# A change to a kernel

A Trainium2 kernel in Tile for eight cores. Each change is traced through the code before it is run; then its result is given, and at the end why.

## The inputs

From the reference program:

~~~python
kernel_name = 'mk_audio_tower_d1_tok_audfeat1024_r4_9bf7d6'
~~~

The reference program's inputs, by name, type and shape, before any split over the cores:

~~~text
x: bfloat16 [16, 256, 256]
L0_tok_W: bfloat16 [512, 256]
L0_tok_b: bfloat16 [256]
L0_attn_Wq: bfloat16 [1024, 256]
L0_attn_Wk: bfloat16 [1024, 256]
L0_attn_Wv: bfloat16 [1024, 256]
L0_attn_Wo: bfloat16 [256, 1024]
L0_attn_bo: bfloat16 [256]
L0_ffn_router_w: bfloat16 [256, 8]
L0_ffn_w1: bfloat16 [8, 256, 256]
L0_ffn_w2: bfloat16 [8, 256, 256]
L0_ffn_shared_gate_up: bfloat16 [256, 512]
L0_ffn_shared_down: bfloat16 [256, 256]
L0_ffn_shared_gate_w: bfloat16 [256, 1]
~~~

## The kernel

This version passes the check below.

~~~python
import contextlib
import concourse.bass as bass
from concourse import mybir
from concourse.libnrt import PhysicalAddress, get_dma_mask_from_physical, logical_to_physical_core_id
from concourse.masks import make_identity
F32 = mybir.dt.float32
BF16 = mybir.dt.bfloat16
U32 = mybir.dt.uint32
I32 = mybir.dt.int32
ACT = mybir.ActivationFunctionType
ALU = mybir.AluOpType
ET = mybir.EngineType
AX = mybir.AxisListType
P = 128
def input_shard_spec():
    return {"x": (("core_a", "core_b", "hbm"), None, None)}
def kernel(tc, ins, outs):
    nc = tc.nc
    out = outs[0]
    x = ins["x"]
    with contextlib.ExitStack() as st:
        cp = st.enter_context(tc.sbuf_pool(name="const", bufs=1))
        wk = st.enter_context(tc.sbuf_pool(name="work", bufs=3))
        dr = st.enter_context(tc.tile_pool(name="dr", bufs=1, space=bass.MemoryType.DRAM))
        pS = st.enter_context(tc.psum_pool(name="psS", bufs=2))
        pM = st.enter_context(tc.psum_pool(name="psM", bufs=4))
        xT = cp.tile([P, 2, 512], BF16, name="xT")
        tw = cp.tile([P, 4, 256], BF16, name="tw")
        tb = cp.tile([P, 256], BF16, name="tb")
        nc.sync.dma_start_transpose(out=xT[:, :, 0:256], in_=x[0])
        twr = ins["L0_tok_W"].rearrange("(k p) e -> p k e", p=P)
        nc.scalar.dma_start(out=tw[:, 2:4], in_=twr[:, 2:4])
        nc.scalar.dma_start(out=tb[:], in_=ins["L0_tok_b"][None, :].to_broadcast([P, 256]))
        nc.sync.dma_start(out=tw[:, 0:2], in_=twr[:, 0:2])
        nc.sync.dma_start_transpose(out=xT[:, :, 256:512], in_=x[1])
        wT = {w: cp.tile([P, 2, 1024], BF16, name=w + "T") for w in ("Wq", "Wk", "Wv")}
        woT = cp.tile([P, 8, 256], BF16, name="woT")
        for hf in range(2):
            for w in ("Wq", "Wk", "Wv"):
                nc.sync.dma_start_transpose(out=wT[w][:, :, 512 * hf:512 * hf + 512], in_=ins["L0_attn_" + w][512 * hf:512 * hf + 512, :])
        bo = cp.tile([P, 256], BF16, name="bo")
        nc.sync.dma_start(out=bo[:], in_=ins["L0_attn_bo"][None, :].to_broadcast([P, 256]))
        nc.sync.dma_start_transpose(out=woT[:], in_=ins["L0_attn_Wo"][:, :])
        rw = cp.tile([P, 2, 9], BF16, name="rw")
        nc.sync.dma_start(out=rw[:, :, 0:8], in_=ins["L0_ffn_router_w"].rearrange("(k p) e -> p k e", p=P))
        nc.sync.dma_start(out=rw[:, :, 8:9], in_=ins["L0_ffn_shared_gate_w"].rearrange("(k p) e -> p k e", p=P))
        w1 = cp.tile([P, 8, 2, 256], BF16, name="w1")
        w2 = cp.tile([P, 8, 2, 256], BF16, name="w2")
        for hf in range(2):
            sl = slice(4 * hf, 4 * hf + 4)
            nc.sync.dma_start(out=w1[:, sl], in_=ins["L0_ffn_w1"][sl].rearrange("e (k p) f -> p e k f", p=P))
            nc.sync.dma_start(out=w2[:, sl], in_=ins["L0_ffn_w2"][sl].rearrange("e (k p) f -> p e k f", p=P))
        sgu = cp.tile([P, 2, 512], BF16, name="sgu")
        nc.sync.dma_start(out=sgu[:], in_=ins["L0_ffn_shared_gate_up"].rearrange("(k p) f -> p k f", p=P))
        sd = cp.tile([P, 2, 256], BF16, name="sd")
        nc.sync.dma_start(out=sd[:], in_=ins["L0_ffn_shared_down"].rearrange("(k p) f -> p k f", p=P))
        warm = cp.tile([P, 512], BF16, name="warm")
        nc.vector.memset(warm[:], 0.0)
        ones = cp.tile([P, 1], BF16, name="ones")
        nc.vector.memset(ones[:], 1.0)
        tiny = cp.tile([P, 1], BF16, name="tiny")
        nhalf = cp.tile([P, 2], F32, name="nhalf")
        nc.vector.memset(nhalf[:], -0.5)
        keep = cp.tile([P, 1], F32, name="keep")
        nc.vector.memset(keep[:], 1.0)
        nc.vector.memset(keep[0:1, :], 0.0)
        ident = cp.tile([P, P], BF16, name="ident")
        make_identity(nc, ident[:])
        iota = cp.tile([P, 8], F32, name="iota")
        for e in range(8):
            nc.gpsimd.memset(iota[:, e:e + 1], float(e))
        V = cp.tile([P, 4, 16, 65], BF16, name="V")
        nc.gpsimd.memset(V[:, :, :, 64:65], 1.0)
        for t in (0, 2):
            nc.gpsimd.memset(V[0:1, t, :, 64:65], 0.0)
        combb = cp.tile([P, 2, 9, 2], BF16, name="combb")
        recv = cp.tile([P, 7, 4, 256], BF16, name="recv")
        def mm(o, l, r, s, e, **kw):
            return nc.tensor.matmul(o, l, r, start=s, stop=e, **kw)
        h = cp.tile([P, 4, 256], F32, name="h")
        hb = cp.tile([P, 4, 256], F32, name="hb")
        h2 = cp.tile([P, 4, 256], F32, name="h2")
        xnT = cp.tile([P, 2, 512], BF16, name="xnT")
        xn2T = cp.tile([P, 2, 512], BF16, name="xn2T")
        oS = cp.tile([P, 4, 1024], BF16, name="oS")
        oT = cp.tile([P, 8, 512], BF16, name="oT")
        den = cp.tile([P, 2, 8, 2, 2], F32, name="den")
        cb = cp.tile([P, 2, 9, 256], BF16, name="cb")
        mine = cp.tile([P, 4, 256], BF16, name="mine")
        def warmup(n):
            pw = pM.tile([P, 512], F32, name="pw", tag="m")
            for _ in range(n):
                mm(pw[:], warm[:, 0:P], warm[:], True, True)
        def token_proj(b, between=None):
            pr = pM.tile([P, 256], F32, name="pr", tag="m")
            for k in range(2):
                mm(pr[:], xT[:, k, b * 256:b * 256 + 1].to_broadcast([P, P]), tw[:, 2 + k, :], k == 0, k == 1)
            if between:
                between()
            rb = wk.tile([P, 256], BF16, name="rb", bufs=2)
            nc.vector.tensor_tensor(rb[:], pr[:], tb[:], op=ALU.add)
            pp = [pM.tile([P, 256], F32, name="pp", tag="m") for j in range(2)]
            for j in range(2):
                t = 2 * b + j
                for k in range(2):
                    mm(pp[j][:], xT[:, k, t * P:(t + 1) * P], tw[:, k, :], k == 0, False)
            for j in range(2):
                mm(pp[j][:], ident[:], rb[:], False, True)
                nc.scalar.activation(h[:, 2 * b + j, :], pp[j][:], ACT.Gelu)
        lnst = {}
        def bn(src, key, b, js=(0, 1)):
            if (key, b) not in lnst:
                lnst[key, b] = wk.tile([P, 2, 6], F32, name="stt")
            for j in js:
                nc.vector.bn_stats(lnst[key, b][:, j, :], src[:, 2 * b + j, :])
        def ln_stats(src, key, b):
            if (key, b) not in lnst:
                bn(src, key, b)
            stt = lnst[key, b]
            mv = wk.tile([P, 2, 2], F32, name="mv")
            ve = wk.tile([P, 2], F32, name="ve")
            rs = wk.tile([P, 2], F32, name="rs")
            for j in range(2):
                nc.vector.bn_aggr(mv[:, j, :], stt[:, j, :])
            nc.vector.tensor_scalar_add(ve[:], mv[:, :, 1], 1e-5)
            nc.gpsimd.tensor_tensor(rs[:], ve[:], nhalf[:], op=ALU.pow)
            lnst[key, b] = mv, rs
        def ln_norm(src, key, b):
            mv, rs = lnst[key, b]
            xn = wk.tile([P, 2, 256], BF16, name="xn")
            for j in range(2):
                nc.vector.tensor_scalar(xn[:, j, :], src[:, 2 * b + j, :], mv[:, j, 0:1], rs[:, j:j + 1], op0=ALU.subtract, op1=ALU.mult)
            lnst[key, b] = xn
        def ln_transpose(dstT, key, b, eng):
            xn = lnst.pop((key, b))
            pt = pM.tile([P, 2, 256], BF16, name="pt", tag="m")
            for j in range(2):
                for k in range(2):
                    nc.tensor.transpose(pt[:, k, j * P:(j + 1) * P], xn[:, j, k * P:(k + 1) * P], ident[:])
            copy(eng, dstT[:, :, b * 256:(b + 1) * 256], pt[:])
        def copy(eng, o, i):
            if eng == "v":
                nc.vector.tensor_copy(o, i)
            else:
                nc.scalar.copy(o, i)
        def v_proj(t, n):
            pv = pM.tile([P, 8, 64], F32, name="pv", tag="m")
            for k in range(2):
                mm(pv[:], xnT[:, k, t * P:(t + 1) * P], wT["Wv"][:, k, n * 512:(n + 1) * 512], k == 0, k == 1)
            dst = V[:, t, 8 * n:8 * n + 8, 0:64]
            if t % 2 == 0:
                nc.scalar.mul(dst, pv[:], keep[:, 0:1])
            else:
                nc.scalar.copy(dst, pv[:])
        qk = {}
        pqs = {}
        def qk_proj(u):
            b, p = divmod(u, 8)
            pq = pM.tile([P, 2, 256], F32, name="pq", tag="m")
            for i, w in enumerate(("Wq", "Wk")):
                for k in range(2):
                    mm(pq[:, i, :], wT[w][:, k, p * P:(p + 1) * P], xnT[:, k, b * 256:(b + 1) * 256], k == 0, k == 1)
            pqs[u] = pq
        def qk_copy(u):
            qk[u] = wk.tile([P, 2, 256], BF16, name="qk", bufs=5)
            pq = pqs.pop(u)
            if u == 0:
                nc.vector.tensor_copy(qk[u][:, 0], pq[:, 0])
                nc.scalar.copy(qk[u][:, 1], pq[:, 1])
            else:
                nc.vector.tensor_copy(qk[u][:], pq[:])
        pe = {}
        def scores(u):
            ps = pS.tile([P, 2, 2, 256], F32, name="ps", tag="s")
            t = qk.pop(u)
            for kt in range(2):
                for hh in range(2):
                    r = slice(64 * hh, 64 * hh + 64)
                    mm(ps[:, hh, kt, :], t[r, 1, kt * P:(kt + 1) * P], t[r, 0, :], True, True)
            pe[u] = wk.tile([P, 2, 2, 256], BF16, name="pe", bufs=3)
            nc.scalar.activation(pe[u][:], ps[:], ACT.Exp, scale=0.125)
        def safe_attention(b):
            toks = slice(b * 256, b * 256 + 256)
            Vf = V[:].rearrange("p t h d -> p t (h d)")
            with tc.For_i(0, 8, 1) as p:
                pq = pM.tile([P, 2, 256], F32, name="pq", tag="m")
                for i, w in enumerate(("Wq", "Wk")):
                    for k in range(2):
                        mm(pq[:, i, :], wT[w][:, k, bass.ds(p * P, P)], xnT[:, k, toks], k == 0, k == 1)
                t = wk.tile([P, 2, 256], BF16, name="qks", bufs=1)
                nc.vector.tensor_copy(t[:], pq[:])
                ps = pS.tile([P, 2, 2, 256], F32, name="ps", tag="s")
                for qt in range(2):
                    for hh in range(2):
                        r = slice(64 * hh, 64 * hh + 64)
                        mm(ps[:, hh, qt, :], t[r, 0, qt * P:(qt + 1) * P], t[r, 1, :], True, True)
                mx = wk.tile([P, 2, 2], F32, name="mx", bufs=1)
                nc.vector.reduce_max(mx[:], ps[:, :, :, 1:256], axis=AX.X)
                nc.vector.tensor_scalar_mul(mx[:], mx[:], -0.125)
                pr = wk.tile([P, 2, 2, 256], BF16, name="prs", bufs=1)
                for hh in range(2):
                    for qt in range(2):
                        nc.scalar.activation(pr[:, hh, qt, :], ps[:, hh, qt, :], ACT.Exp, bias=mx[:, hh, qt:qt + 1], scale=0.125)
                nc.vector.memset(pr[:, :, :, 0:1], 0.0)
                pt = pM.tile([P, 2, 2, 256], BF16, name="ptp", tag="m")
                for hh in range(2):
                    for qt in range(2):
                        for kt in range(2):
                            nc.tensor.transpose(pt[:, hh, kt, qt * P:(qt + 1) * P], pr[:, hh, qt, kt * P:(kt + 1) * P], ident[:])
                pp = wk.tile([P, 2, 2, 256], BF16, name="pps", bufs=1)
                nc.vector.tensor_copy(pp[:], pt[:])
                po = pM.tile([P, 2, 2, 65], F32, name="po", tag="m")
                for qt in range(2):
                    for hh in range(2):
                        for kt in range(2):
                            mm(po[:, qt, hh, :], pp[:, hh, kt, qt * P:(qt + 1) * P], Vf[:, 2 * b + kt, bass.ds(p * 130 + hh * 65, 65)], kt == 0, kt == 1)
                dn = wk.tile([P, 2, 2], F32, name="dns", bufs=1)
                nc.vector.tensor_scalar_add(dn[:], po[:, :, :, 64], 1e-10)
                nc.vector.reciprocal(dn[:], dn[:])
                ob = wk.tile([P, 2, 2, 64], BF16, name="obs", bufs=1)
                nc.vector.tensor_tensor(ob[:], po[:, :, :, 0:64], dn[:].unsqueeze(3).to_broadcast([P, 2, 2, 64]), op=ALU.mult)
                pto = pM.tile([P, 256], BF16, name="pto", tag="m")
                for j in range(2):
                    nc.tensor.transpose(pto[:, j * P:(j + 1) * P], ob[:, j].rearrange("p h d -> p (h d)"), ident[:])
                nc.vector.tensor_copy(oT[:, bass.ds(p, 1), toks].rearrange("p o t -> p (o t)"), pto[:])
        pos = {}
        def attend(u):
            b, p = divmod(u, 8)
            pp = pe.pop(u)
            po = pM.tile([P, 2, 2, 65], F32, name="po", tag="m")
            for qt in range(2):
                for hh in range(2):
                    for kt in range(2):
                        mm(po[:, qt, hh, :], pp[:, hh, kt, qt * P:(qt + 1) * P], V[:, 2 * b + kt, 2 * p + hh, :], kt == 0, kt == 1)
            pos[u] = po
        def attend_den(u):
            b, p = divmod(u, 8)
            nc.vector.tensor_scalar_add(den[:, b, p], pos[u][:, :, :, 64], 1e-10)
        rcs = {}
        def attend_rec(u):
            b, p = divmod(u, 8)
            rcs[u] = wk.tile([P, 2, 2], F32, name="rc")
            nc.vector.reciprocal(rcs[u][:], den[:, b, p])
        def attend_norm(u):
            b, p = divmod(u, 8)
            ov = oS[:, 2 * b:2 * b + 2, p * P:(p + 1) * P].rearrange("p t (h d) -> p t h d", h=2)
            nc.vector.tensor_tensor(ov, pos.pop(u)[:, :, :, 0:64], rcs.pop(u)[:].unsqueeze(3).to_broadcast([P, 2, 2, 64]), op=ALU.mult)
        def o_transpose(u, eng):
            b, p = divmod(u, 8)
            pto = pM.tile([P, 256], BF16, name="pto", tag="m")
            for j in range(2):
                nc.tensor.transpose(pto[:, j * P:(j + 1) * P], oS[:, 2 * b + j, p * P:(p + 1) * P], ident[:])
            copy(eng, oT[:, p, b * 256:(b + 1) * 256], pto[:])
        def wo_proj(b, j):
            py = pM.tile([P, 256], F32, name="py", tag="m")
            t = 2 * b + j
            for p in range(8):
                mm(py[:], oT[:, p, t * P:(t + 1) * P], woT[:, p, :], p == 0, p == 7)
            nc.vector.tensor_tensor(h2[:, t, :], py[:], hb[:, t, :], op=ALU.add)
        rt = {}
        def router_logits(b):
            pl = pM.tile([P, 2, 9], F32, name="pl", tag="m")
            for j in range(2):
                t = 2 * b + j
                for k in range(2):
                    mm(pl[:, j, :], xn2T[:, k, t * P:(t + 1) * P], rw[:, k, :], k == 0, k == 1)
            lg = wk.tile([P, 2, 9], F32, name="lg")
            nc.vector.tensor_copy(lg[:], pl[:])
            rt[b] = [lg]
        def router_top(b):
            lg = rt[b][0]
            top = wk.tile([P, 2, 8], F32, name="top")
            idx = wk.tile([P, 2, 8], U32, name="idx")
            for j in range(2):
                nc.vector.max(out=top[:, j, :], in_=lg[:, j, 0:8])
            for j in range(2):
                nc.vector.max_index(idx[:, j, :], top[:, j, :], lg[:, j, 0:8])
            nc.vector.tensor_tensor(lg[:, :, 0:8], lg[:, :, 0:8], top[:, :, 0:1].to_broadcast([P, 2, 8]), op=ALU.subtract)
            rt[b] = [lg, idx]
        def router_tanh(b):
            lg, idx = rt[b]
            th = wk.tile([P, 2, 9], F32, name="thr")
            nc.scalar.activation(th[:], lg[:], ACT.Tanh, scale=0.5)
            rt[b] = [th, idx]
        def router_mask(b):
            th, idx = rt[b]
            idf = wk.tile([P, 2, 2], F32, name="idf")
            m1 = wk.tile([P, 2, 8], F32, name="m1")
            m2 = wk.tile([P, 2, 8], F32, name="m2")
            rt[b] = [th, m1]
            ib = iota[:].unsqueeze(1).to_broadcast([P, 2, 8])
            nc.vector.tensor_copy(idf[:], idx[:, :, 0:2])
            yield
            nc.vector.tensor_tensor(m1[:], ib, idf[:, :, 0:1].to_broadcast([P, 2, 8]), op=ALU.is_equal)
            nc.vector.tensor_tensor(m2[:], ib, idf[:, :, 1:2].to_broadcast([P, 2, 8]), op=ALU.is_equal)
            yield
            nc.vector.tensor_tensor(m1[:], m1[:], m2[:], op=ALU.add)
        def router_rest(b):
            th, m1 = rt[b]
            ex = wk.tile([P, 2, 8], F32, name="ex")
            sm = wk.tile([P, 2], F32, name="sm")
            rsm = wk.tile([P, 2], F32, name="rsm")
            nc.vector.tensor_scalar(ex[:], th[:, :, 0:8], -1.0, 1.0, op0=ALU.mult, op1=ALU.add)
            yield
            nc.vector.reciprocal(ex[:], ex[:])
            yield
            nc.vector.scalar_tensor_tensor(ex[:], th[:, :, 0:8], 1.0, ex[:], op0=ALU.add, op1=ALU.mult)
            yield
            nc.vector.reduce_sum(sm[:], ex[:], axis=AX.X)
            yield
            nc.vector.tensor_tensor(m1[:], m1[:], ex[:], op=ALU.mult)
            yield
            nc.vector.reciprocal(rsm[:], sm[:])
            yield
            nc.vector.tensor_scalar(combb[:, b, 8, :].unsqueeze(2), th[:, :, 8:9], 0.5, 0.5, op0=ALU.mult, op1=ALU.add)
            yield
            nc.vector.tensor_tensor(combb[:, b, 0:8, :].rearrange("p e j -> p j e"), m1[:], rsm[:].unsqueeze(2).to_broadcast([P, 2, 8]), op=ALU.mult)
        def steps(g, n=99):
            for _ in range(n):
                if next(g, "end") == "end":
                    break
        def router_spread(b):
            cd = dr.tile([18, P], BF16, name="cd%d" % b, tag="cd%d" % b)
            with nc.allow_non_contiguous_dma(reason="2304 combine weights, transposed on their way to DRAM"):
                nc.sync.dma_start(out=cd[:].rearrange("x p -> p x"), in_=combb[:, b].rearrange("p e j -> p (e j)"))
            cf = cd[:].rearrange("(e j) p -> e (j p)", j=2)
            for lo, hi in ((0, 4), (4, 9)):
                nc.sync.dma_start(out=cb[:, b, lo:hi], in_=cf[lo:hi].unsqueeze(0).to_broadcast([P, hi - lo, 256]))
        acc = {}
        pgs = {}
        hss = {}
        def moe_hidden(b, j):
            toks = slice(b * 256, b * 256 + 256)
            ps = pS.tile([P, 2, 2, 256], F32, name="ps", tag="s")
            for i in range(2):
                for f in range(2):
                    for k in range(2):
                        lw = w1[:, 2 * j + i, k, f * P:(f + 1) * P] if j < 4 else sgu[:, k, i * 256 + f * P:i * 256 + (f + 1) * P]
                        mm(ps[:, i, f, :], lw, xn2T[:, k, toks], k == 0, k == 1)
            if (b, j) not in hss:
                hss[b, j] = wk.tile([P, 2, 2, 256], BF16, name="hs", bufs=10)
            hs = hss[b, j]
            n = 2 if j < 4 else 1
            nc.scalar.activation(hs[:, 0:n], ps[:, 0:n], ACT.Silu)
            if j == 4:
                pgs[b] = ps
        def moe_gate(b):
            hs = hss[b, 4]
            nc.vector.tensor_tensor(hs[:, 0], hs[:, 0], pgs.pop(b)[:, 1], op=ALU.mult)
        def moe_scale(b, j, half=None):
            hs = hss[b, j]
            for i in (half,) if half is not None else range(2 if j < 4 else 1):
                nc.vector.tensor_tensor(hs[:, i], hs[:, i], cb[:, b, 2 * j + i:2 * j + i + 1, :].to_broadcast([P, 2, 256]), op=ALU.mult)
        def moe_out(b, j, t, last):
            hs = hss[b, j]
            first = (b, t) not in acc
            if first:
                acc[b, t] = pM.tile([P, 256], F32, name="acc", tag="m")
            n = 2 if j < 4 else 1
            for i in range(n):
                for f in range(2):
                    r2 = w2[:, 2 * j + i, f, :] if j < 4 else sd[:, f, :]
                    mm(acc[b, t][:], hs[:, i, f, t * P:(t + 1) * P], r2, first and i == 0 and f == 0, last and i == n - 1 and f == 1)
        def finish(b, t):
            nc.vector.tensor_tensor(mine[:, 2 * b + t, :], acc[b, t][:], h2[:, 2 * b + t, :], op=ALU.add)
        st.enter_context(tc.manual_schedule(engines={ET.PE, ET.Activation, ET.DVE, ET.Pool, ET.SP}))
        warmup(6)
        token_proj(0)
        bn(h, "a", 0)
        ln_stats(h, "a", 0)
        token_proj(1)
        nc.scalar.activation(tiny[:], ones[:], ACT.Exp)
        warmup(4)
        ln_norm(h, "a", 0)
        ln_transpose(xnT, "a", 0, "v")
        qk_proj(0)
        qk_copy(0)
        v_proj(0, 0)
        bn(h, "a", 1)
        qk_proj(1)
        qk_copy(1)
        ln_stats(h, "a", 1)
        scores(0)
        v_proj(1, 0)
        qk_proj(2)
        qk_copy(2)
        for t in range(4):
            nc.gpsimd.tensor_tensor(hb[:, t, :], h[:, t, :], bo[:], op=ALU.add)
        for s in range(7):
            nc.gpsimd.memset(recv[:, s], 0.0)
        cc = st.enter_context(tc.collective(replica_groups=[list(range(8))], shared_outs=[recv[:]], sems=3))
        late = {0: [lambda: ln_norm(h, "a", 1)], 1: [lambda: v_proj(0, 1)], 2: [lambda: ln_transpose(xnT, "a", 1, "v")], 3: [lambda: v_proj(1, 1)], 5: [lambda: v_proj(2, 0)], 6: [lambda: v_proj(3, 0)],
                9: [lambda: wo_proj(0, 0), lambda: bn(h2, "b", 0, (0,)), lambda: wo_proj(0, 1), lambda: bn(h2, "b", 0, (1,)), lambda: ln_stats(h2, "b", 0)],
                10: [lambda: v_proj(2, 1), lambda: ln_norm(h2, "b", 0)],
                11: [lambda: v_proj(3, 1), lambda: ln_transpose(xn2T, "b", 0, "a")],
                12: [lambda: router_logits(0), lambda: router_top(0)]}
        g1 = wk.tile([P, 64], F32, name="g1", bufs=1)
        g2 = wk.tile([P, 64], F32, name="g2", bufs=1)
        cnt = wk.tile([P, 1], F32, name="cnt", bufs=1)
        cntb = wk.tile([P, 1], BF16, name="cntb", bufs=1)
        flag = wk.tile([1, 1], I32, name="flag", bufs=1)
        dall = den[:].rearrange("p a b c d -> p (a b c d)")
        rest = None
        def project(u):
            if u < 16:
                qk_proj(u)
                qk_copy(u)
        for u in range(16):
            if u < 2:
                scores(u + 1)
            elif u % 2 == 0:
                if u < 14:
                    scores(u + 1)
                    scores(u + 2)
            else:
                project(u + 3)
            attend(u)
            if u == 13:
                router_tanh(0)
                rest = router_mask(0)
            if u == 14:
                steps(rest)
                rest = router_rest(0)
            attend_den(u)
            if rest:
                steps(rest, 1)
            attend_rec(u)
            if u == 15:
                nc.vector.tensor_scalar(g1[:], dall, 1e-2, None, op0=ALU.is_ge)
            if rest:
                steps(rest, 1)
            attend_norm(u)
            if u < 2 or u % 2 == 0:
                project(u + 3)
            if u == 13:
                scores(15)
            for f in late.get(u, ()):
                f()
            if u == 14:
                moe_hidden(0, 0)
                steps(rest, 2)
            if 0 < u < 15:
                o_transpose(u - 1, "v" if u < 9 else "a")
        def send(i, ts):
            for arm in tc.SwitchCoreId([ET.Pool], n=512):
                r = arm.logical % 8
                if r == 0:
                    if i == 0:
                        cc.wait_entry_barrier(synchronizes=[recv[:]])
                    total = 0
                    for s in range(1, 8):
                        sp = logical_to_physical_core_id(arm.logical + s, arm.node_id_4)
                        total += bin(get_dma_mask_from_physical(sp, arm.pa.phys)).count("1")
                    cc.wait_inc(cc.sems[i], total, acquire=[recv[:, :, ts, :]])
                else:
                    dp = logical_to_physical_core_id(arm.logical - r, arm.node_id_4)
                    pa = PhysicalAddress.from_phys(dp, node_id=arm.node_id_4)
                    cc.remote_dma(recv[:, r - 1, ts, :], mine[:, ts, :], remote_sem=cc.sems[i], pid=pa.pnc, routing_id=pa.rid, dma_engine_mask=get_dma_mask_from_physical(arm.pa.phys, dp))
        ot = out.rearrange("(r b) n d -> n r b d", b=2)
        def store(b, j):
            for lo, hi in (((127, 255),) if j else ((15, 127), (0, 15))):
                s = slice(0, 128) if j else slice(lo + 1, hi + 1)
                nc.sync.dma_start(out=ot[lo:hi, 0, b, :], in_=mine[s, 2 * b + j, :])
            for lo, hi in (((127, 255),) if j else ((15, 127), (0, 15))):
                s = slice(0, 128) if j else slice(lo + 1, hi + 1)
                nc.sync.dma_start(out=ot[lo:hi, 1:8, b, :], in_=recv[s, :, 2 * b + j, :])
        nc.vector.scalar_tensor_tensor(g2[:], dall, 1e30, g1[:], op0=ALU.is_le, op1=ALU.mult)
        steps(rest, 1)
        nc.vector.reduce_sum(cnt[:], g2[:], axis=AX.X)
        steps(rest, 1)
        nc.vector.tensor_copy(cntb[:], cnt[:])
        steps(rest)
        router_spread(0)
        moe_hidden(0, 1)
        o_transpose(14, "v")
        pf = pM.tile([1, 1], F32, name="pf", tag="m")
        mm(pf[:], cntb[:], ones[:], True, True)
        nc.vector.tensor_copy(flag[:], pf[:])
        o_transpose(15, "v")
        moe_hidden(0, 2)
        good = nc.values_load(flag[0:1, 0:1], min_val=0, max_val=8192)
        with tc.If(good < 8192):
            for b in range(2):
                safe_attention(b)
            for j in range(2):
                wo_proj(0, j)
            ln_stats(h2, "b", 0)
            ln_norm(h2, "b", 0)
            ln_transpose(xn2T, "b", 0, "a")
            router_logits(0)
            router_top(0)
            router_tanh(0)
            steps(router_mask(0))
            steps(router_rest(0))
            router_spread(0)
            for j in range(3):
                moe_hidden(0, j)
        wo_proj(1, 0)
        bn(h2, "b", 1, (0,))
        wo_proj(1, 1)
        bn(h2, "b", 1, (1,))
        ln_stats(h2, "b", 1)
        moe_hidden(0, 3)
        moe_hidden(0, 4)
        moe_scale(0, 0)
        ln_norm(h2, "b", 1)
        moe_scale(0, 1)
        moe_out(0, 0, 0, False)
        moe_out(0, 0, 1, False)
        ln_transpose(xn2T, "b", 1, "v")
        moe_scale(0, 2, 0)
        moe_out(0, 1, 0, False)
        router_logits(1)
        moe_scale(0, 2, 1)
        router_top(1)
        router_tanh(1)
        rest = router_mask(1)
        steps(rest, 2)
        moe_gate(0)
        steps(rest)
        rest = router_rest(1)
        moe_out(0, 1, 1, False)
        steps(rest)
        router_spread(1)
        moe_out(0, 2, 0, False)
        moe_out(0, 2, 1, False)
        moe_hidden(1, 4)
        moe_scale(0, 3)
        moe_hidden(1, 0)
        moe_out(0, 3, 0, False)
        moe_out(0, 3, 1, False)
        moe_scale(0, 4)
        moe_gate(1)
        for t in range(2):
            moe_out(0, 4, t, True)
            finish(0, t)
        send(0, slice(0, 2))
        store(0, 1)
        store(0, 0)
        moe_hidden(1, 1)
        moe_hidden(1, 2)
        moe_hidden(1, 3)
        for j in range(5):
            moe_scale(1, j)
        for t in range(2):
            for j in range(5):
                moe_out(1, j, t, j == 4)
            finish(1, t)
            send(1 + t, slice(2 + t, 3 + t))
            store(1, t)
~~~

## The check

Each version is built for the chip and then run in the instruction-level simulator with its race detector on. The run must end, and the outputs must be finite and agree with the reference within bounds. A version can fail by a data race, a semaphore race, a deadlock, NaN or inf, wrong values, a read of memory that it has not written, or a refusal by the build. The simulator fills memory that was never written with NaN and refuses most reads of bytes that still belong to an earlier tile. Tile gives a tile its slot at its first write; tiles of one tag take their slots in the order in which the code first writes them, while other ready work may be reordered; a deadlock over slots is found when the kernel is built.

## Change 1, to the kernel above

~~~diff
--- before.py
+++ after.py
@@ -108,31 +108,29 @@
                 mm(pp[j][:], ident[:], rb[:], False, True)
                 nc.scalar.activation(h[:, 2 * b + j, :], pp[j][:], ACT.Gelu)
         lnst = {}
+        xns = {}
+        def ln_tiles(key, b):
+            if (key, b) not in lnst:
+                lnst[key, b] = [cp.tile([P, 2, n], F32, name="ln%s%d%d" % (key, b, i)) for i, n in enumerate((6, 2, 1, 1))]
+            return lnst[key, b]
         def bn(src, key, b, js=(0, 1)):
-            if (key, b) not in lnst:
-                lnst[key, b] = wk.tile([P, 2, 6], F32, name="stt")
+            stt = ln_tiles(key, b)[0]
             for j in js:
-                nc.vector.bn_stats(lnst[key, b][:, j, :], src[:, 2 * b + j, :])
-        def ln_stats(src, key, b):
-            if (key, b) not in lnst:
-                bn(src, key, b)
-            stt = lnst[key, b]
-            mv = wk.tile([P, 2, 2], F32, name="mv")
-            ve = wk.tile([P, 2], F32, name="ve")
-            rs = wk.tile([P, 2], F32, name="rs")
+                nc.vector.bn_stats(stt[:, j, :], src[:, 2 * b + j, :])
+        def ln_stats(key, b):
+            stt, mv, ve, rs = ln_tiles(key, b)
             for j in range(2):
                 nc.vector.bn_aggr(mv[:, j, :], stt[:, j, :])
-            nc.vector.tensor_scalar_add(ve[:], mv[:, :, 1], 1e-5)
-            nc.gpsimd.tensor_tensor(rs[:], ve[:], nhalf[:], op=ALU.pow)
-            lnst[key, b] = mv, rs
+            nc.vector.tensor_scalar_add(ve[:, :, 0], mv[:, :, 1], 1e-5)
+            nc.gpsimd.tensor_tensor(rs[:, :, 0], ve[:, :, 0], nhalf[:], op=ALU.pow)
         def ln_norm(src, key, b):
-            mv, rs = lnst[key, b]
+            _, mv, _, rs = ln_tiles(key, b)
             xn = wk.tile([P, 2, 256], BF16, name="xn")
             for j in range(2):
-                nc.vector.tensor_scalar(xn[:, j, :], src[:, 2 * b + j, :], mv[:, j, 0:1], rs[:, j:j + 1], op0=ALU.subtract, op1=ALU.mult)
-            lnst[key, b] = xn
+                nc.vector.tensor_scalar(xn[:, j, :], src[:, 2 * b + j, :], mv[:, j, 0:1], rs[:, j, :], op0=ALU.subtract, op1=ALU.mult)
+            xns[key, b] = xn
         def ln_transpose(dstT, key, b, eng):
-            xn = lnst.pop((key, b))
+            xn = xns.pop((key, b))
             pt = pM.tile([P, 2, 256], BF16, name="pt", tag="m")
             for j in range(2):
                 for k in range(2):
@@ -251,12 +249,19 @@
             for j in range(2):
                 nc.tensor.transpose(pto[:, j * P:(j + 1) * P], oS[:, 2 * b + j, p * P:(p + 1) * P], ident[:])
             copy(eng, oT[:, p, b * 256:(b + 1) * 256], pto[:])
-        def wo_proj(b, j):
-            py = pM.tile([P, 256], F32, name="py", tag="m")
+        pys = {}
+        def wo_mm(b, j):
+            if (b, j) not in pys:
+                pys[b, j] = pM.tile([P, 256], F32, name="py", tag="m")
             t = 2 * b + j
             for p in range(8):
-                mm(py[:], oT[:, p, t * P:(t + 1) * P], woT[:, p, :], p == 0, p == 7)
-            nc.vector.tensor_tensor(h2[:, t, :], py[:], hb[:, t, :], op=ALU.add)
+                mm(pys[b, j][:], oT[:, p, t * P:(t + 1) * P], woT[:, p, :], p == 0, p == 7)
+        def wo_add(b, j):
+            t = 2 * b + j
+            nc.vector.tensor_tensor(h2[:, t, :], pys.pop((b, j))[:], hb[:, t, :], op=ALU.add)
+        def wo_proj(b, j):
+            wo_mm(b, j)
+            wo_add(b, j)
         rt = {}
         def router_logits(b):
             pl = pM.tile([P, 2, 9], F32, name="pl", tag="m")
@@ -367,7 +372,7 @@
         warmup(6)
         token_proj(0)
         bn(h, "a", 0)
-        ln_stats(h, "a", 0)
+        ln_stats("a", 0)
         token_proj(1)
         nc.scalar.activation(tiny[:], ones[:], ACT.Exp)
         warmup(4)
@@ -379,7 +384,7 @@
         bn(h, "a", 1)
         qk_proj(1)
         qk_copy(1)
-        ln_stats(h, "a", 1)
+        ln_stats("a", 1)
         scores(0)
         v_proj(1, 0)
         qk_proj(2)
@@ -390,7 +395,7 @@
             nc.gpsimd.memset(recv[:, s], 0.0)
         cc = st.enter_context(tc.collective(replica_groups=[list(range(8))], shared_outs=[recv[:]], sems=3))
         late = {0: [lambda: ln_norm(h, "a", 1)], 1: [lambda: v_proj(0, 1)], 2: [lambda: ln_transpose(xnT, "a", 1, "v")], 3: [lambda: v_proj(1, 1)], 5: [lambda: v_proj(2, 0)], 6: [lambda: v_proj(3, 0)],
-                9: [lambda: wo_proj(0, 0), lambda: bn(h2, "b", 0, (0,)), lambda: wo_proj(0, 1), lambda: bn(h2, "b", 0, (1,)), lambda: ln_stats(h2, "b", 0)],
+                9: [lambda: wo_proj(0, 0), lambda: bn(h2, "b", 0, (0,)), lambda: wo_proj(0, 1), lambda: bn(h2, "b", 0, (1,)), lambda: ln_stats("b", 0)],
                 10: [lambda: v_proj(2, 1), lambda: ln_norm(h2, "b", 0)],
                 11: [lambda: v_proj(3, 1), lambda: ln_transpose(xn2T, "b", 0, "a")],
                 12: [lambda: router_logits(0), lambda: router_top(0)]}
@@ -473,18 +478,24 @@
         router_spread(0)
         moe_hidden(0, 1)
         o_transpose(14, "v")
+        o_transpose(15, "v")
+        wo_mm(1, 0)
         pf = pM.tile([1, 1], F32, name="pf", tag="m")
         mm(pf[:], cntb[:], ones[:], True, True)
         nc.vector.tensor_copy(flag[:], pf[:])
-        o_transpose(15, "v")
+        wo_add(1, 0)
+        bn(h2, "b", 1, (0,))
         moe_hidden(0, 2)
+        wo_mm(1, 1)
         good = nc.values_load(flag[0:1, 0:1], min_val=0, max_val=8192)
         with tc.If(good < 8192):
             for b in range(2):
                 safe_attention(b)
-            for j in range(2):
-                wo_proj(0, j)
-            ln_stats(h2, "b", 0)
+            wo_mm(1, 1)
+            for b, j in ((0, 0), (0, 1), (1, 0)):
+                wo_proj(b, j)
+                bn(h2, "b", b, (j,))
+            ln_stats("b", 0)
             ln_norm(h2, "b", 0)
             ln_transpose(xn2T, "b", 0, "a")
             router_logits(0)
@@ -495,11 +506,9 @@
             router_spread(0)
             for j in range(3):
                 moe_hidden(0, j)
-        wo_proj(1, 0)
-        bn(h2, "b", 1, (0,))
-        wo_proj(1, 1)
+        wo_add(1, 1)
         bn(h2, "b", 1, (1,))
-        ln_stats(h2, "b", 1)
+        ln_stats("b", 1)
         moe_hidden(0, 3)
         moe_hidden(0, 4)
         moe_scale(0, 0)
@@ -542,8 +551,11 @@
         moe_hidden(1, 3)
         for j in range(5):
             moe_scale(1, j)
+        for j in range(2):
+            for t in range(2):
+                moe_out(1, j, t, False)
         for t in range(2):
-            for j in range(5):
+            for j in range(2, 5):
                 moe_out(1, j, t, j == 4)
             finish(1, t)
             send(1 + t, slice(2 + t, 3 + t))
~~~

### Trace

1. The hunks in order.
 - LN helpers: `stt`, `mv`, `ve`, `rs` leave pool `wk` and become persistent `cp` tiles from `ln_tiles(key, b)`; `xn` is kept in a new dict `xns`; `ln_stats` loses `src` and its fallback call of `bn`.
 - `wo_proj` is split into `wo_mm` (PE, PSUM tag "m", dict `pys`) and `wo_add` (DVE).
 - Calls of `ln_stats` are adapted: prologue twice, `late[9]` once.
 - Around the flag: `o_transpose(15)` and `wo_mm(1, 0)` go ahead of `pf`; `wo_add(1, 0)` and `bn(h2, "b", 1, (0,))` follow the flag copy; `wo_mm(1, 1)` comes after `moe_hidden(0, 2)`, ahead of `tc.If`.
 - Inside the If: `wo_mm(1, 1)` again, then `wo_proj` plus `bn` for (0,0), (0,1), (1,0).
 - After the If: `wo_add(1, 1)` and the second `bn` only.
 - Tail: `moe_out(1, j, t)` for j = 0, 1 runs over both t first; then j = 2..4 per t.

2. LN tiles, names and shapes. The comprehension makes widths 6, 2, 1, 1 with names `lna00`..`lnb13`, 16 distinct names. The `wT` comprehension already relies on `name=` to keep tiles apart in this `bufs=1` pool, so no two share a slot. Operands: `bn_stats` writes `stt[:, j, :]`, 6 wide; `bn_aggr` writes `mv[:, j, :]`, 2 wide. `ve[:, :, 0]` is [P,2] against `mv[:, :, 1]` [P,2], and the GpSimd pow has [P,2] for `rs`, `ve` and `nhalf`, all fp32 in SBUF. `rs[:, j, :]` is a [P,1] pointer scalar with the same dtype as `mv[:, j, 0:1]`, which the Trainium skill requires of two pointer scalars on VectorE. All start at partition 0, so the quadrant hang does not arise. Growth is a few hundred bytes per partition and the visible tiles come to roughly 150 KiB, so space is not in question.

3. Does every `ln_stats` find both halves of `stt` written? ("a",0) and ("a",1) each follow `bn(h, "a", b)`, js (0, 1). ("b",0) in `late[9]` follows `bn` for (0,) and (1,). ("b",1) follows `bn(h2, "b", 1, (0,))` ahead of the If and `(1,)` after it. The If body's `ln_stats("b", 0)` follows its own two `bn` calls for b = 0. No half is missing, so dropping the fallback is harmless.

4. `xns`: ("b",0) is set at u = 10 and popped at u = 11; the If body sets and pops it again; ("b",1) is set and popped after the If. No KeyError, and `xn` with three buffers never has more than two tiles live.

5. PSUM slots of tag "m" (4) ahead of the If. First writes in order: pto14, pto15, py(1,0), pf, py(1,1). PE order: `moe_hidden(0, 1)`, transposes 14 and 15, `wo_mm(1, 0)`, pf, `moe_hidden(0, 2)`, `wo_mm(1, 1)`. DVE order: copy of pto14, copy of pto15, flag copy, `wo_add(1, 0)`, `bn`. The fifth tile waits for a release such as pto14's, whose copy is first on DVE and depends only on PE work already issued. `wo_mm(1, 0)` needs `oT[:, 6..7, 256:384]`, written by those two copies, which do not wait on it. The flag copy waits for pf, behind `wo_mm(1, 0)` on PE; of DVE's work, that in turn waits only for what is ahead of the flag copy. No cycle. `moe_hidden(0, 2)` takes an "s" slot freed by a Silu on ACT, which waits on neither.

6. Data of the early `wo_mm(1, 0)`: `oT` for b = 1 holds p = 0..5 from `o_transpose(8..13)`, called at u = 9..14, and p = 6, 7 from the two calls above. All eight blocks are written before the read. `hb[:, 2]` was written by GpSimd in the prologue.

7. Does a live py(1,1) across the If starve the If body? At entry py(1,0) is released by its `wo_add`, pf by the flag copy, and both pto by their copies, so one of four slots is held. A trip of `safe_attention` uses pq, ptp, po, pto. pq is finished by the `t` copy before ptp is written; ptp by the `pp` copy before po; po by the `ob` multiply before pto. At most one or two are live, and three slots are free. A strict rotation over the four slots would put a tile of the first trip on the held slot; the allocator takes a slot from a free pool, so the held slot is skipped. The loop's eight trips leave nothing live. Later tiles in the If (py for (0,0), (0,1), (1,0), pt, pl) are each finished before two more are needed.

8. Is the right value in py(1,1) on both paths? Not taken: the earlier `wo_mm(1, 1)` is read by `wo_add(1, 1)`. Taken: `wo_mm(1, 1)` in the body finds `(1, 1)` in `pys`, hence the same tile, and p == 0 carries `start`, which overwrites. It stands after both `safe_attention` calls, so it reads the repaired `oT`. `wo_add(1, 1)` is traced after the If, on the same tile, and Tile orders it behind both writers. The tile's release depends on all accessors, that read included. Each pM tile pads to its own bank, so no other group's `start` clears its bits and no bank is shared.

9. Is the rest of b = 1 redone on the taken path? `wo_proj(1, 0)` finds its `pys` entry popped, makes a new tile, rewrites `h2[:, 2]`, and `bn(h2, "b", 1, (0,))` rewrites `stt[:, 0]` in the persistent tile. The write in the body lands in the very tile read after the If. `h2[:, 3]` and `stt[:, 1]` are written after it on both paths. For b = 0 the rows, statistics, `xn2T`, the router and the hidden tiles j = 0..2 are redone. Nothing computed before the flag stays stale. WAR of `safe_attention`'s DVE writes to `oT` against the PE reads of the earlier `wo_mm` is a tracked cross-engine dependency.

10. After the If: DVE runs `wo_add(1, 1)`, `bn`, `ln_stats("b", 1)`. GpSimd then computes `rs` and `ln_norm` reads it, as separate tracked tiles. py(1,1) is released before `moe_out(0, 0, 0)` begins acc(0,0). acc(0,0), acc(0,1), pt and pl then fill at most four slots; pt and pl are evacuated by DVE and ACT-independent copies without needing a fifth.

11. Tail. acc(1,0) and acc(1,1) are first written at j = 0, after `finish(0, t)` has been issued on DVE for both acc(0, t). Two groups are open at once, which the Trainium skill's PSUM page warns against only within one bank × quadrant; these are separate tiles in separate banks. `first` is true at j = 0 alone and `last` at j = 4 alone, so each group sums j = 0, 1, 2, 3, 4 exactly once. `moe_scale(1, 0..4)` all precede, with no DVE wait on these matmuls until `finish(1, 0)`. `finish(1, 0)` follows t = 0's j = 4, and `send(1)` carries slice 2:3, then `send(2)` slice 3:4; semaphores and totals are untouched.

12. Forecast: no fault was found. The riskiest new access is `wo_add(1, 1)`'s read of a PSUM tile held across the If; it is closed by the body's `wo_mm(1, 1)` on the same `pys` entry after `safe_attention`, and by the three slots left to the body. The residual risk is the builder's handling of a slot held over a conditional containing loops. The version is expected to pass.

Verdict before the run: it passes the check (chance of passing: 85 in 100).

### Result

The version deadlocked.

~~~text
concourse.bass_interp.DeadlockException: Deadlock detected!
Tile pq_981 (needed by I-969, BassTileLoopBlock from kernel.py::183) is waiting for a slot of tag 'm' of pool 'psM' (bufs=4); only 1 of that tag's slots is held (by py_945), but this control-flow block can't start until as many are free as its body uses.
If the tiles on a line above must be live at the same time, raise bufs= for their tag or give some of them another tag.
Core 0 deadlocked waiting for tile slot pq_981 (space=PSUM, bytes=262144, tag=Some("m_psM_106")) in instruction I-969
Core 0, ins I-1031, BassTileLoopBlock from kernel.py::183 deadlocked waiting for instruction I-1030, InstTensorCopy from kernel.py::223 to complete in instruction I-1031
Core 0, ins I-1031, BassTileLoopBlock from kernel.py::183 deadlocked waiting for instruction I-1026, InstTensorTensor from kernel.py::219 to start in instruction I-1031
Core 0, ins I-1031, BassTileLoopBlock from kernel.py::183 deadlocked waiting for instruction I-971, BassTileBranchHintPlaceholder from kernel.py::183 to start in instruction I-1031
Core 0, ins I-1031, BassTileLoopBlock from kernel.py::183 deadlocked waiting for instruction I-1012, InstTensorCopy from kernel.py::209 to start in instruction I-1031
Core 0, ins I-1031, BassTileLoopBlock from kernel.py::183 deadlocked waiting for instruction I-987, InstTensorCopy from kernel.py::189 to start in instruction I-1031
Core 0, ins I-1031, BassTileLoopBlock from kernel.py::183 deadlocked waiting for instruction I-1023, InstTensorScalarPtr from kernel.py::216 to start in instruction I-1031
Core 0, ins I-1031, BassTileLoopBlock from kernel.py::183 deadlocked waiting for instruction I-1028, InstMatmult from kernel.py::222 to start in instruction I-1031
Core 0, ins I-1031, BassTileLoopBlock from kernel.py::183 deadlocked waiting for instruction I-973, BassTileBranchHintPlaceholder from kernel.py::183 to start in instruction I-1031
[cut]
~~~

## Trying a fix

The message puts `pq_981` behind loop block I-969, the `tc.For_i` of `safe_attention` (line 183), while `py_945` holds one of tag "m"'s four slots. A trip first-writes four tiles of that tag: pq, ptp, po and pto. The loop cannot start until as many slots are free as its body uses, and 4 - 1 leaves three. Of the tiles written before the If, only py(1,1) is read after it: the change's early `wo_mm(1, 1)` writes it and `wo_add(1, 1)` after the If reads it. That read waits for the If, whose loop waits for the slot. Step 7 counted tiles live at once. The message is cut, but this pair closes the cycle. One repair is to leave no "m" tile held over the If. Adding into `h2` before it does so without moving `wo_mm(1, 1)` or spending banks; the body then redoes row (1,1).

~~~diff
--- before.py
+++ after.py
@@ -488,10 +488,11 @@
         moe_hidden(0, 2)
         wo_mm(1, 1)
+        wo_add(1, 1)
+        bn(h2, "b", 1, (1,))
         good = nc.values_load(flag[0:1, 0:1], min_val=0, max_val=8192)
         with tc.If(good < 8192):
             for b in range(2):
                 safe_attention(b)
-            wo_mm(1, 1)
-            for b, j in ((0, 0), (0, 1), (1, 0)):
+            for b, j in ((0, 0), (0, 1), (1, 0), (1, 1)):
                 wo_proj(b, j)
                 bn(h2, "b", b, (j,))
@@ -507,6 +508,4 @@
             for j in range(3):
                 moe_hidden(0, j)
-        wo_add(1, 1)
-        bn(h2, "b", 1, (1,))
         ln_stats("b", 1)
         moe_hidden(0, 3)
~~~

Every "m" tile written before the If now has its last reader before it, so all four slots can be free for the loop. In the body, `wo_proj(1, 1)` makes a new tile, since `pys` was popped, and rewrites `h2[:, 3]` and `stt[:, 1]`, both persistent, from the repaired `oT`. No tile or byte is added per slot. The remaining risk is a second fault that the build deadlock hid, likeliest in the reordered tail, where two accumulators stay open in separate slots. Chance of passing: 91 in 100.

The patched version passed the check.

The run confirms that the reordered build ends and that the outputs agree with the reference; the patched version was not run on a chip. The patch cures the fault. It keeps both early `wo_mm` calls and gives up the late `wo_add(1, 1)`, which, with its `bn`, is repeated on the taken path. Cutting the loop body to three tag "m" tiles is another place, untested. "Of the tiles written before the If, only py(1,1)" is false: `hss[0, 0]` is also read after it; the claim holds within tag "m".

## Why change 1 failed

The deciding rule comes from the message: a control-flow block whose body first-writes every tile of a tag that it uses, as this loop does for "m", starts only once as many slots of that tag are free as its body uses, however few of them are live at once. Before the change, both `wo_proj` calls for b = 1 stood after the If, so each `py` tile was written and read on the same side of it. The early `wo_mm(1, 0)` is harmless because `wo_add(1, 0)` also precedes the If.

On a chip. The build stops while the instructions are being ordered, so no program exists and nothing reaches a chip.

The trace in hindsight. Step 7 visited the place and closed it wrongly: "At most one or two are live, and three slots are free." It assumed that a loop body takes its slots one at a time, as straight-line code does, so that only the peak of live tiles mattered.

Its remark that the allocator skips the held slot does not help, because skipping it adds no free slot. The step had named the four tiles of the body and the three free slots, but never set one count against the other.

Step 12 repeats the error with "the three slots left to the body", though it names the right tile and the right residual risk. Step 8's account of one tile shared by both paths was never run: the build stopped, and in the patched version the body makes a new `py` tile for (1, 1). The trace named no second fault, and the passing run showed none behind the first.

To carry over. When a change keeps a tile live across a Tile If or loop, count the slots of its tag that each control-flow body uses, one for each tile it writes first, up to `bufs`, against the slots left free, not only the peak live at once. Here four used and `bufs=4` leave no slot for a holder.
